# A change to a kernel

A Trainium2 kernel in Tile for eight cores. Each change is traced through the code before it is run; then its result is given, and at the end why.

## The inputs

From the reference program:

~~~python
kernel_name = 'mk_adj_ffn_d1_adj_r2_437445'
~~~

The reference program's inputs, by name, type and shape, before any split over the cores:

~~~text
x: bfloat16 [2048, 512]
adj: bfloat16 [2048, 2048]
L0_gnn_W_seq: bfloat16 [512, 512]
L0_gnn_a1: bfloat16 [32]
L0_gnn_a2: bfloat16 [32]
L0_gnn_W_out: bfloat16 [512, 512]
L0_gnn_b_out: bfloat16 [512]
L0_ffn_gate: bfloat16 [8, 512]
L0_ffn_corr_bias: bfloat16 [8]
L0_ffn_w1: bfloat16 [8, 256, 256]
L0_ffn_w2: bfloat16 [8, 256, 256]
L0_ffn_fc1_w: bfloat16 [256, 512]
L0_ffn_fc2_w: bfloat16 [512, 256]
L0_ffn_up_w: bfloat16 [2048, 512]
L0_ffn_down_w: bfloat16 [512, 2048]
~~~

## The kernel

This version passes the check below. Parts that the changes do not touch are left out, as marked.

~~~python
import contextlib
import numpy as np
import ml_dtypes
import concourse.tile as tile
import concourse.bass as bass
from concourse import mybir
from concourse.libnrt import logical_to_physical_core_id, get_dma_mask_from_physical, PhysicalAddress
A = mybir.AluOpType
ACT = mybir.ActivationFunctionType
AX = mybir.AxisListType
bf = mybir.dt.bfloat16
hf = mybir.dt.float16
f32 = mybir.dt.float32
G = [list(range(8))]
ALL = ("core_a", "core_b", "hbm")
NA = 8
NV = 16 - NA
NP = 4
IT = [(0, 96), (96, 96), (192, 64)]
SLIM = 7.5
WLIM = 2.4
def input_shard_spec():
    return {
        "x": (ALL, None),
        "adj": (ALL, None),
        "L0_ffn_up_w": (ALL, None),
        "L0_ffn_down_w": (None, ALL),
        "L0_ffn_w1": (ALL, None, None),
        "L0_ffn_w2": (ALL, None, None),
        "L0_ffn_fc1_w": (ALL, None),
        "L0_ffn_fc2_w": (ALL, None),
    }
def _consts(nc):
# ... lines 34 to 54 left out
    idx[:] = np.tile(-np.arange(8) * 2.4e-7, 2)[None]
# ... lines 56 to 63 left out
def exact_attention(tc, ins, xall, ident, Em, hid):
    nc = tc.nc
    V, S, T = nc.vector, nc.scalar, nc.tensor
    pid = V.partition_id()
    with tc.sbuf_pool(name="ex1", bufs=1) as e1, tc.psum_pool(name="exp", bufs=1) as ep:
        adjn = e1.tile([128, 2048], bf, name="exadj")
        Wb = adjn[:].rearrange("p (k d) -> p k d", k=4)
        nc.sync.dma_start(out=Wb, in_=ins["L0_gnn_W_seq"].rearrange("(k p) d -> p k d", p=128))
        W = e1.tile([128, 4, 512], f32, name="exW")
        V.tensor_copy(out=W[:], in_=Wb)
        ab = e1.tile([128, 2, 32], bf, name="exab")
        for q, nm in enumerate(("L0_gnn_a1", "L0_gnn_a2")):
            nc.sync.dma_start(out=ab[:, q, :], in_=ins[nm].rearrange("(o d) -> o d", o=1).broadcast_to([128, 32]))
        af = e1.tile([128, 2, 32], f32, name="exaf")
        V.tensor_copy(out=af[:], in_=ab[:])
        idf = e1.tile([128, 128], f32, name="exid")
        V.tensor_copy(out=idf[:], in_=ident)
        Eh = e1.tile([16, 128], f32, name="exE")
        eps = e1.tile([128, 1], f32, name="exeps")
        V.memset(eps[:], 1e-5)
        seq = e1.tile([128, 16, 512], f32, name="exseq")
        s2T = e1.tile([16, 2048], f32, name="exs2T")
        sc = e1.tile([128, 2048], f32, name="exsc")
        one = e1.tile([128, 512], f32, name="exone")
        xn = e1.tile([128, 512], f32, name="exxn")
        xnT = e1.tile([128, 4, 128], f32, name="exxnT")
        st = e1.tile([128, 6], f32, name="exst")
        mv = e1.tile([128, 2], f32, name="exmv")
        rs = e1.tile([128, 1], f32, name="exrs")
        sn = e1.tile([128, 2, 16], f32, name="exsn")
        s1 = e1.tile([128, 256], f32, name="exs1")
        den = e1.tile([128, 1], f32, name="exden")
        sh = e1.tile([128, 16, 32], f32, name="exsh")
        src = e1.tile([128, 512], bf, name="exsrc")
        y = e1.tile([128, 512], f32, name="exy")
        pT = e1.tile([128, 4, 128], f32, name="expT")
        sj = e1.tile([16, 512], f32, name="exsj")
        o = e1.tile([128, 32], f32, name="exo")
        shv = sh[:].rearrange("p a b -> p (a b)")
        ps = ep.tile([128, 4, 128], f32, name="exps")
        po = ep.tile([128, 512], f32, name="expo")
# ... lines 105 to 156 left out
def kernel(tc, ins, outs):
    nc = tc.nc
    V, S, P, T, Y = nc.vector, nc.scalar, nc.gpsimd, nc.tensor, nc.sync
    c_a, c_r, c_b, c_f0, c_f1, c_i = _consts(nc)
    c_f = [c_f0, c_f0, c_f1]
    with tc.sbuf_pool(name="w", bufs=1) as w:
# ... lines 163 to 165 left out
        def wt(shape, dt, name):
            return w.tile(shape, dt, name=name)
        def wa(shape, dt, name):
            return attp.tile(shape, dt, name=name)
        def wp(shape, dt, name):
            return prep.tile(shape, dt, name=name)
        warm = wt([128, 512], bf, "warm")
        ca = wt([128, 256], bf, "ca")
        xt = wt([128, 2, 512], bf, "xt")
# ... lines 175 to 179 left out
        ones = wt([128, 128], bf, "ones")
        epsc = wt([128, 1], f32, "epsc")
        identh = wt([128, 128], hf, "identh")
        B8 = wt([128, 8, 3328], bf, "B8")
        gT = wt([128, 4, 8], bf, "gT")
        xall = wt([128, 8, 2, 512], bf, "xall")
        xm1 = wt([128, 2, 512], f32, "xm1")
        hid = wt([128, 2, 512], hf, "hid")
        bad = wt([128, 4], f32, "bad")
        mw = wt([128, 2], f32, "mw")
        badh = wt([128, 1], bf, "badh")
# ... lines 191 to 194 left out
        wn_up = wp([128, 2, 512], bf, "wn_up")
        wn_dn = wp([128, 4, 256], bf, "wn_dn")
        wn_1 = wp([128, 2, 256], bf, "wn_1")
        wn_2 = wp([128, 2, 256], bf, "wn_2")
        wn_f1 = wp([32, 512], bf, "wn_f1")
        wn_f2 = wp([64, 256], bf, "wn_f2")
        gate = wp([8, 512], bf, "gate")
        xT0 = wp([128, 4, 256], bf, "xT0")
        WT = wp([128, 4, 512], bf, "WT")
# ... lines 204 to 207 left out
        At = [wa([n + 32, 2048], bf, f"At{k}") for k, (_, n) in enumerate(IT)]
        D = [wa([n + 32, NA * n], hf, f"D{k}") for k, (_, n) in enumerate(IT)]
        adjT = wa([128, 16, 256], bf, "adjT")
        VSl = [wa([128, 546], hf, f"VSl{t}") for t in range(2)]
        TVl = [wa([128, 33 * NA], hf, f"TVl{t}") for t in range(2)]
        VS8 = [wa([128, 8, 546], hf, f"VS8{t}") for t in range(2)]
        TV8 = [wa([128, 8, 33 * NA], hf, f"TV8{t}") for t in range(2)]
        Tn = wa([32, 256], bf, "Tn")
        Bl = wa([128, 3328], bf, "Bl")
        R = wa([128, NV, 256], hf, "R")
        ident = ca[:, 0:128]
        maskA = ca[:, 128:256].rearrange("p (k c) -> p k c", k=4)
        E = Em[:].rearrange("p (h c) -> p h c", h=16)
        manual = contextlib.ExitStack()
        manual.enter_context(tc.manual_schedule())
        with tc.psum_pool(name="pre", bufs=5) as pre, \
                tc.psum_pool(name="adp", bufs=3) as adp:
            dps = adp.tile([128, 512], f32, name="dps", tag="atp")
            def pt(shape, dt, name):
                return pre.tile(shape, dt, name=name, tag="pre")
            def idle(n, cols=512):
                for _ in range(n):
                    T.matmul(dps[:, 0:cols], lhsT=warm[:, 0:128], rhs=warm[:, 0:cols], start=True, stop=True)
            V.memset(warm[:], 0.0)
            S.dma_start(out=ca[:], in_=c_a[:, :])
            Y.dma_start(out=xt[:], in_=ins["x"].rearrange("(t p) d -> p t d", p=128))
            wsv = ins["L0_gnn_W_seq"].rearrange("(k p) d -> p k d", p=128)
            S.dma_start(out=Wseq[:, 0:2], in_=wsv[:, 0:2])
# ... lines 236 to 240 left out
            P.dma_start(out=av[:, 1:2], in_=ins["L0_gnn_a2"].rearrange("(p o) -> p o", o=1))
            P.memset(ones[:], 1.0)
            for k, (i0, n) in enumerate(IT):
                Y.dma_start(out=At[k][0:n, :], in_=ins["adj"][i0:i0 + n, :])
            Y.dma_start(out=Em[:], in_=c_b[:, :])
            for k, (i0, n) in enumerate(IT):
                Y.dma_start(out=D[k][n:n + 32, :], in_=c_f[k][:, :])
            Y.dma_start(out=wn_up[:], in_=ins["L0_ffn_up_w"].rearrange("(t p) d -> p t d", p=128))
            Y.dma_start(out=wn_dn[:], in_=ins["L0_ffn_down_w"].rearrange("(t p) f -> p t f", p=128))
            Y.dma_start(out=wn_1[:], in_=ins["L0_ffn_w1"][0].rearrange("(t p) f -> p t f", p=128))
            Y.dma_start(out=wn_2[:], in_=ins["L0_ffn_w2"][0].rearrange("(t p) f -> p t f", p=128))
            Y.dma_start(out=wn_f1[:], in_=ins["L0_ffn_fc1_w"][:, :])
            Y.dma_start(out=wn_f2[:], in_=ins["L0_ffn_fc2_w"][:, :])
            Y.dma_start(out=gate[:], in_=ins["L0_ffn_gate"][:, :])
            Y.dma_start(out=Wout[:], in_=ins["L0_gnn_W_out"].rearrange("(k p) d -> p k d", p=128))
            Y.dma_start(out=bout[:], in_=ins["L0_gnn_b_out"].rearrange("(o d) -> o d", o=1))
            Y.dma_start(out=cbias[:], in_=ins["L0_ffn_corr_bias"].rearrange("(o d) -> o d", o=1).broadcast_to([128, 8]))
            Y.dma_start(out=negidx[:], in_=c_i[:, :])
            coll = tc.collective(
                replica_groups=G,
                shared_outs=[a[n:n + 32, :] for a, (_, n) in zip(At, IT)] + [v[:] for v in VS8] + [v[:] for v in TV8],
                sems=8,
            )
            with coll as cc:
                V.tensor_copy(out=identh[:], in_=ident)
                V.memset(VSl[0][:, 545:546], 0.0)
                V.memset(VSl[1][:, 545:546], 0.0)
                st = [wp([128, 6], f32, f"st{t}") for t in range(2)]
                mv = [wp([128, 2], f32, f"mv{t}") for t in range(2)]
                nm = [wp([128, 1], f32, f"nm{t}") for t in range(2)]
# ... lines 271 to 273 left out
                for t in range(2):
                    for dt in range(4):
                        T.transpose(xps[t][:, dt, :], xt[:, t, dt * 128:(dt + 1) * 128], ident)
                    S.copy(out=xT0[:, :, t * 128:(t + 1) * 128], in_=xps[t][:])
                P.tensor_scalar(out=xm1[:], in0=xt[:], scalar1=-1.0, scalar2=None, op0=A.add)
                for t in range(2):
                    V.bn_stats(out=st[t][:], in_=xt[:, t, :])
                for t in range(2):
                    V.bn_aggr(out=mv[t][:], in_=st[t][:])
# ... lines 283 to 288 left out
                idle(4, 256)
                wps = [pt([128, 2, 512], bf, f"wtp{kk}") for kk in range(2)]
                for dt in range(4):
                    for kt in range(4):
                        T.transpose(wps[kt // 2][:, kt % 2, dt * 128:(dt + 1) * 128], Wseq[:, dt, kt * 128:(kt + 1) * 128], ident)
                arep = pt([128, 2], f32, "arep")
                T.matmul(arep[:], lhsT=Rep[:], rhs=av[:], start=True, stop=True)
                acol = wp([128, 2], f32, "acol")
                Ab = wp([128, 4, 32], bf, "Ab")
                S.copy(out=WT[:, 0, :], in_=wps[0][:, 0, :])
                V.tensor_copy(out=WT[:, 2, :], in_=wps[1][:, 0, :])
                S.copy(out=WT[:, 1, :], in_=wps[0][:, 1, :])
                V.tensor_copy(out=WT[:, 3, :], in_=wps[1][:, 1, :])
                V.tensor_copy(out=acol[:], in_=arep[:])
                for q in range(2):
                    V.tensor_scalar(out=Ab[:, :, q * 16:q * 16 + 16], in0=maskA[:, :, q * 16:q * 16 + 16], scalar1=acol[:, q:q + 1], scalar2=None, op0=A.mult)
                csp = pt([128, 512], f32, "csp")
                for dt in range(4):
                    T.matmul(csp[:], lhsT=ones[:], rhs=Wseq[:, dt, :], start=(dt == 0), stop=(dt == 3))
                S.copy(out=cs[:], in_=csp[:])
                sq = wp([128, 512], f32, "sq")
                cn = wp([128, 4], f32, "cn")
                for kt in range(3):
                    S.activation(out=sq[:], in_=WT[:, kt, :], func=ACT.Square, accum_out=cn[:, kt:kt + 1])
# ... lines 313 to 320 left out
                sps = []
                def seq_mm(t):
                    sp = pt([128, 512], f32, f"sp{t}")
                    for dt in range(4):
                        T.matmul(sp[:], lhsT=xT0[:, dt, t * 128:(t + 1) * 128], rhs=Wseq[:, dt, :], start=(dt == 0), stop=(dt == 3))
                    sps.append(sp)
                seq_mm(0)
                cwp_ = pt([128, 32], f32, "cwp_")
                for q in range(2):
                    for dt in range(4):
                        T.matmul(cwp_[:], lhsT=ones[:], rhs=Wa[:, q, dt, :], start=(q + dt == 0), stop=(q + dt == 4))
                snp = pt([128, 2, 32], f32, "snp")
                for t in range(2):
# ... lines 334 to 336 left out
                seq_mm(1)
                V.scalar_tensor_tensor(out=seq[0][:], in0=cs[:], scalar=nm[0][:, 0:1], in1=sps[0][:], op0=A.mult, op1=A.add)
                csa = wp([128, 32], f32, "csa")
                S.copy(out=csa[:], in_=cwp_[:])
                ss = [wp([128, 32], f32, f"ss{t}") for t in range(2)]
                tf = [wp([128, 16], f32, f"tf{t}") for t in range(2)]
# ... lines 343 to 347 left out
                for t in range(2):
                    V.scalar_tensor_tensor(out=ss[t][:], in0=csa[:], scalar=nm[t][:, 0:1], in1=snp[:, t, :], op0=A.mult, op1=A.add)
                for t in range(2):
                    V.tensor_scalar(out=ss[t][:], in0=ss[t][:], scalar1=rs[t][:, 0:1], scalar2=None, op0=A.mult)
# ... lines 352 to 355 left out
                for t in range(2):
                    S.activation(out=VSl[t][:, 528:544], in_=ss[t][:, 16:32], func=ACT.Exp, scale=0.8)
                    S.activation(out=vsv[t][:, :, 32], in_=ss[t][:, 16:32], func=ACT.Exp, scale=0.2)
                for t in range(2):
                    S.activation(out=rh[t][:], in_=ss[t][:, 0:16], func=ACT.Exp, scale=-0.8)
                ap = []
                adj_todo = [(q, jj, k) for q in range(4) for jj in range(4) for k in range(3)]
                def adj_mm(n):
                    for _ in range(n):
                        q, jj, k = adj_todo.pop(0)
                        if len(ap) <= q:
                            ap.append(adp.tile([128, 4, 256], bf, name="atp", tag="atp"))
                        j, (i0, m) = q * 4 + jj, IT[k]
                        T.transpose(ap[q][:, jj, i0:i0 + m], At[k][0:m, j * 128:(j + 1) * 128], ident[0:m, 0:m])
                def adj_copy(q, eng):
                    eng(out=adjT[:, q * 4:q * 4 + 4, :], in_=ap[q][:])
                adj_mm(10)
                for t in range(2):
                    V.tensor_scalar(out=tb[t][:, 0], in0=tf[t][:], scalar1=-1.0, scalar2=None, op0=A.mult)
                tTp = pt([32, 256], bf, "tTp")
                for t in range(2):
                    V.scalar_tensor_tensor(out=tb[t][:, 1], in0=tf[t][:], scalar=-1.0, in1=tb[t][:, 0], op0=A.mult, op1=A.subtract)
                    T.transpose(tTp[:, t * 128:(t + 1) * 128], tb[t][:].rearrange("p a b -> p (a b)"), ident)
                V.tensor_scalar(out=v2r[0][:], in0=v2[0][:], scalar1=rs[0][:, 0:1], scalar2=None, op0=A.mult)
                S.copy(out=Tn[:], in_=tTp[:])
                inc_t = 0
                for k, (i0, n) in enumerate(IT):
                    inc_t += cc.remote_dma_broadcast_einops(
                        At[k][n:n + 32, :].rearrange("p (r f) -> p r f", r=8), Tn[:], remote_sem=cc.sems[0],
                        repeat="R p f -> S p R f")
                rTp = pt([16, 256], hf, "rTp")
                for t in range(2):
                    T.transpose(rTp[:, t * 128:(t + 1) * 128], rh[t][:], identh[:])
                S.copy(out=rT[:], in_=rTp[:])
                adj_mm(14)
                adj_copy(0, S.copy)
                inc = []
                for t in range(2):
                    if t:
                        V.scalar_tensor_tensor(out=seq[1][:], in0=cs[:], scalar=nm[1][:, 0:1], in1=sps[1][:], op0=A.mult, op1=A.add)
                        V.tensor_scalar(out=v2r[1][:], in0=v2[1][:], scalar1=rs[1][:, 0:1], scalar2=None, op0=A.mult)
                    V.tensor_tensor(out=vsv[t][:, :, 0:32], in0=seq[t][:].rearrange("p (h e) -> p h e", e=32),
                                    in1=v2r[t][:, :, None].broadcast_to([128, 16, 32]), op=A.mult)
                    V.tensor_reduce(out=VSl[t][:, 544:545], in_=ss[t][:], axis=AX.X, op=A.max, apply_absolute_value=True)
                    inc.append(cc.remote_dma_broadcast_einops(VS8[t][:], VSl[t][:], remote_sem=cc.sems[1 + t], repeat="R p f -> S p R f"))
                rp = pt([128, 3, 16], hf, "rp")
                for k, (i0, n) in enumerate(IT):
                    T.transpose(rp[0:n, k, :], rT[:, i0:i0 + n], identh[0:16, 0:16])
                for k, (i0, n) in enumerate(IT):
                    V.tensor_copy(out=rn[0:n, k, :], in_=rp[0:n, k, :])
                def diag(k, eng):
                    i0, n = IT[k]
                    eng.tensor_tensor(out=D[k][0:n, :].rearrange("p (h i) -> p h i", h=NA),
                                      in0=identh[0:n, None, 0:n].broadcast_to([n, NA, n]),
                                      in1=rn[0:n, k, 0:NA][:, :, None].broadcast_to([n, NA, n]), op=A.mult)
                diag(0, V)
                diag(1, P)
                for hh in range(0, NV, 2):
                    m = min(2, NV - hh)
                    ps = pt([128, 2, 256], f32, f"Rp{hh}")
                    for q in range(m):
                        T.matmul(ps[:, q, :], lhsT=E[:, NA + hh + q, :], rhs=rT[:], start=True, stop=True)
                    S.copy(out=R[:, hh:hh + m, :], in_=ps[:, 0:m, :])
                for t in range(2):
                    V.tensor_tensor(out=TVl[t][:].rearrange("p (h e) -> p h e", e=33), in0=vsv[t][:, 0:NA, :],
                                    in1=VSl[t][:, 528:528 + NA][:, :, None].broadcast_to([128, NA, 33]), op=A.mult)
                    inc.append(cc.remote_dma_broadcast_einops(TV8[t][:], TVl[t][:], remote_sem=cc.sems[3 + t], repeat="R p f -> S p R f"))
                diag(2, P)
                adj_copy(1, V.tensor_copy)
                adj_mm(12)
                adj_copy(2, S.copy)
                adj_mm(12)
                adj_copy(3, V.tensor_copy)
                S.activation(out=sq[:], in_=WT[:, 3, :], func=ACT.Square, accum_out=cn[:, 3:4])
                V.tensor_reduce(out=mw[:, 0:1], in_=cn[:], axis=AX.X, op=A.max)
                V.tensor_scalar(out=bad[:, 2:3], in0=mw[:, 0:1], scalar1=WLIM, scalar2=None, op0=A.is_gt)
                cc.wait_inc(cc.sems[0], inc_t, acquire=[a[n:n + 32, :] for a, (_, n) in zip(At, IT)])
                cc.wait_inc(cc.sems[1], inc[0], acquire=[VS8[0][:]])
                cc.wait_inc(cc.sems[2], inc[1], acquire=[VS8[1][:]])
                cc.wait_inc(cc.sems[3], inc[2], acquire=[TV8[0][:]])
                cc.wait_inc(cc.sems[4], inc[3], acquire=[TV8[1][:]])
        with tc.psum_pool(name="acc", bufs=1, reuse_waits="tile") as accp, \
                tc.psum_pool(name="z", bufs=2, reuse_waits="tile") as zp, tc.psum_pool(name="wtr", bufs=1, reuse_waits="tile") as wtr, \
                tc.sbuf_pool(name="pb", bufs=2, reuse_waits="tile") as pb:
            acc = [accp.tile([128, 495], f32, name=f"acc{k}") for k in range(2)]
            accl = accp.tile([128, 3, 33], f32, name="accl")
            for a_ in (acc[0][:], acc[1][:], accl[:].rearrange("p a b -> p (a b)")):
                T.matmul(a_, lhsT=warm[:, 0:128], rhs=warm[:, 0:a_.shape[1]], start=True, stop=False, skip_group_check=True)
            def accum(it, h0, h1, lhsT, rhs):
                out = accl[:, it, :] if h0 == 15 else acc[it][:, h0 * 33:h1 * 33]
                T.matmul(out, lhsT=lhsT, rhs=rhs, start=False, stop=True, skip_group_check=True)
            def tr_block(dst, pairs, n, eng):
                ps = wtr.tile([128, 1024], bf, name="wtr")
                for (c0, src, kp) in pairs:
                    T.transpose(ps[:, c0:c0 + kp], src, ident[0:kp, 0:kp])
                eng(out=dst, in_=ps[:, 0:n])
            def weights(i):
                if i == 0:
                    tr_block(Bl[:, 0:1024], [(dt * 256 + ft * 128, wn_up[:, ft, dt * 128:(dt + 1) * 128], 128) for dt in range(4) for ft in range(2)], 1024, S.copy)
                elif i == 1:
                    tr_block(Bl[:, 1024:2048], [(ft * 512 + dt * 128, wn_dn[:, dt, ft * 128:(ft + 1) * 128], 128) for dt in range(4) for ft in range(2)], 1024, V.tensor_copy)
                elif i == 2:
                    pr = [(lt * 256 + nt * 128, wn_1[:, nt, lt * 128:(lt + 1) * 128], 128) for nt in range(2) for lt in range(2)]
                    pr += [(512 + nt * 256 + lt * 128, wn_2[:, lt, nt * 128:(nt + 1) * 128], 128) for nt in range(2) for lt in range(2)]
                    tr_block(Bl[:, 2048:3072], pr, 1024, S.copy)
                elif i == 3:
                    pr = [(dt * 32, wn_f1[:, dt * 128:(dt + 1) * 128], 32) for dt in range(4)]
                    pr += [(128 + lt * 64, wn_f2[:, lt * 128:(lt + 1) * 128], 64) for lt in range(2)]
                    tr_block(Bl[:, 3072:3328], pr, 256, V.tensor_copy)
                    return cb8.remote_dma_broadcast_einops(B8[:], Bl[:], remote_sem=cb8.sems[0], repeat="R p f -> S p R f")
                elif i == 4:
                    ps = wtr.tile([128, 4, 8], bf, name="wtr")
                    for dt in range(4):
                        T.transpose(ps[:, dt, :], gate[:, dt * 128:(dt + 1) * 128], ident[0:8, 0:8])
                    V.tensor_copy(out=gT[:], in_=ps[:])
            order = [(t, r) for t in range(2) for r in range(8)]
            NS = len(order)
            lin = [(t, r, it) for t, r in order for it in range(2)]
            prev = None
            for n_ in range(NS):
                chunks = [[], [], []]
                if prev is not None:
                    pm_, tp, rp_ = prev
                    vec = [(it, h) for it in range(2) for h in range(NA + NP, 16)]
                    chunks = [vec, [(0, h) for h in range(NA)], [(1, h) for h in range(NA)] + [(it, h) for it in range(2) for h in range(NA, NA + NP)]]
                if n_ < NS:
                    t, r = order[n_]
                    jt = r * 2 + t
                    Pm = pb.tile([128, 16, 256], hf, name="Pm")
                    Q = pb.tile([128, NV, 256], hf, name="Q")
                    for hh in range(NV):
                        tcol = 528 + NA + hh
                        V.tensor_scalar(out=Q[:, hh, :], in0=R[:, hh, :], scalar1=VS8[t][:, r, tcol:tcol + 1], scalar2=None, op0=A.max)
                        if hh == NP - 1:
                            P.tensor_tensor(out=Pm[:, NA:NA + NP, :], in0=Q[:, 0:NP, :], in1=adjT[:, jt, None, :].broadcast_to([128, NP, 256]), op=A.mult)
                    V.tensor_tensor(out=Pm[:, NA + NP:16, :], in0=Q[:, NP:, :], in1=adjT[:, jt, None, :].broadcast_to([128, NV - NP, 256]), op=A.mult)
                for k, (i0, n) in enumerate(IT):
                    if n_ < NS:
                        z = zp.tile([128, 1024], f32, name="z")
                        tot = NA * n
                        for c0 in range(0, tot, 512):
                            c1 = min(tot, c0 + 512)
                            T.matmul(z[:, c0:c1], lhsT=At[k][:, jt * 128:(jt + 1) * 128], rhs=D[k][:, c0:c1], start=True, stop=True)
                        S.activation(out=Pm[:, 0:NA, i0:i0 + n], in_=z[:, 0:tot].rearrange("p (h i) -> p h i", h=NA), func=ACT.Relu)
                    if prev is not None:
                        for it, h in chunks[k]:
                            accum(it, h, h + 1, pm_[:, h, it * 128:it * 128 + 128], VS8[tp][:, rp_, h * 33:(h + 1) * 33])
                    if n_ >= 3 and k < 2:
                        for _ in range(1 + (n_ >= 10 and k == 0)):
                            if lin:
                                tl, rl, it = lin.pop(0)
                                accum(it, 0, NA, adjT[:, rl * 2 + tl, it * 128:it * 128 + 128], TV8[tl][:, rl, :])
                if n_ in (0, 1, 2):
                    weights(n_)
                if n_ == 2:
                    bcoll = tc.collective(replica_groups=G, shared_outs=[B8[:], xall[:]], sems=2)
                    cb8 = bcoll.__enter__()
                    inc_x = cb8.remote_dma_broadcast_einops(
                        xall[:].rearrange("p r t d -> p r (t d)"), xt[:].rearrange("p t d -> p (t d)"), remote_sem=cb8.sems[1], repeat="R p f -> S p R f")
                    inc_b = weights(3)
                    weights(4)
                if n_ == 14:
                    rv = nc.values_load(flag[0:1, 0:1], min_val=0, max_val=1024)
                if n_ == 3:
                    for it in range(2):
                        for j in range(16):
                            T.matmul(accl[:, 2, 1 + it:2 + it], lhsT=adjT[:, j, it * 128:it * 128 + 128], rhs=ones[:, 0:1], start=False, stop=True, skip_group_check=True)
                if n_ == 5:
                    V.tensor_scalar(out=bad[:, 0:2], in0=accl[:, 2, 1:3], scalar1=0.5, scalar2=None, op0=A.is_lt)
                if n_ == 10:
                    sx = wt([128, 2], f32, "sx")
                    for tt in range(2):
                        V.tensor_reduce(out=sx[:, tt:tt + 1], in_=VS8[tt][:, :, 544], axis=AX.X, op=A.max)
                    V.tensor_scalar(out=mw[:], in0=sx[:], scalar1=SLIM, scalar2=None, op0=A.is_gt)
                    V.tensor_tensor(out=bad[:, 3:4], in0=mw[:, 0:1], in1=mw[:, 1:2], op=A.add)
                    V.tensor_reduce(out=mw[:, 0:1], in_=bad[:], axis=AX.X, op=A.add)
                    V.tensor_copy(out=badh[:], in_=mw[:, 0:1])
                if n_ == 11:
                    T.matmul(accl[0:1, 2, 0:1], lhsT=badh[:], rhs=ones[:, 0:1], start=False, stop=True, skip_group_check=True)
                if n_ == 12:
                    V.tensor_copy(out=flag[:], in_=accl[0:1, 2, 0:1])
                prev = (Pm, t, r)
            pm_, tp, rp_ = prev
            for it in range(2):
                for tl, rl, i2 in [l for l in lin if l[2] == it]:
                    accum(it, 0, NA, adjT[:, rl * 2 + tl, it * 128:it * 128 + 128], TV8[tl][:, rl, :])
                for h in list(range(NA + NP, 16)) + list(range(NA + NP)):
                    accum(it, h, h + 1, pm_[:, h, it * 128:it * 128 + 128], VS8[tp][:, rp_, h * 33:(h + 1) * 33])
            rc = [wt([128, 16], f32, f"rc{it}") for it in range(2)]
            for it in range(2):
                av_ = acc[it][:].rearrange("p (h e) -> p h e", e=33)
                V.reciprocal(out=rc[it][:, 15:16], in_=accl[:, it, 32:33])
                V.reciprocal(out=rc[it][:, 0:15], in_=av_[:, :, 32])
                hv = hid[:, it, :].rearrange("p (h e) -> p h e", e=32)
                V.tensor_scalar(out=hv[:, 15, :], in0=accl[:, it, 0:32], scalar1=rc[it][:, 15:16], scalar2=None, op0=A.mult)
                V.tensor_tensor(out=hv[:, 0:15, :], in0=av_[:, :, 0:32], in1=rc[it][:, 0:15, None].broadcast_to([128, 15, 32]), op=A.mult)
        manual.close()
        cb8.wait_inc(cb8.sems[0], inc_b, acquire=[B8[:]])
        cb8.wait_inc(cb8.sems[1], inc_x, acquire=[xall[:]])
        bcoll.__exit__(None, None, None)
        pre_scope.close()
        att_scope.close()
        with tc.If(rv > 0):
            exact_attention(tc, ins, xall, ident, Em, hid)
        postp = att_scope.enter_context(tc.sbuf_pool(name="postsb", bufs=1, reuse_waits="tile"))
        rot = att_scope.enter_context(tc.sbuf_pool(name="rot", bufs=3, reuse_waits="tile"))
        def wq(shape, dt, name):
            return postp.tile(shape, dt, name=name)
# ... lines 564 to 576 left out
        with tc.psum_pool(name="ptr", bufs=2, reuse_waits="tile") as ptr, tc.psum_pool(name="ppw", bufs=2, reuse_waits="tile") as ppw, \
                tc.psum_pool(name="pup", bufs=3, reuse_waits="tile") as pup, tc.psum_pool(name="psm", bufs=1, reuse_waits="tile") as psm, \
                tc.manual_schedule(engines={mybir.EngineType.PE, mybir.EngineType.Activation, mybir.EngineType.DVE, mybir.EngineType.Pool}):
            dp2 = psm.tile([128, 512], f32, name="dps2", tag="sm")
            def idle(n, cols=256):
                for _ in range(n):
                    T.matmul(dp2[:, 0:cols], lhsT=warm[:, 0:128], rhs=warm[:, 0:cols], start=True, stop=True)
            pw = [ppw.tile([128, 512], f32, name="pw", tag="pw") for _ in range(2)]
            ex = [rot.tile([128, 512], f32, name="ex") for _ in range(2)]
# ... lines 586 to 588 left out
            for t in range(2):
                T.matmul(pw[t][:], lhsT=ones[0:1, :], rhs=bout[:], start=True, stop=False)
            for t in range(2):
                ps = ptr.tile([128, 4, 128], hf, name="tr", tag="tr")
                for k in range(4):
                    T.transpose(ps[:, k, :], hid[:, t, k * 128:(k + 1) * 128], identh[:])
                (V.tensor_copy if t else S.copy)(out=hidT[:, :, t * 128:(t + 1) * 128], in_=ps[:])
            idle(3)
            for t in range(2):
                for k in range(4):
                    T.matmul(pw[t][:], lhsT=hidT[:, k, t * 128:(t + 1) * 128], rhs=Wout[:, k, :], start=False, stop=(k == 3))
                S.activation(out=ex[t][:], in_=pw[t][:], func=ACT.Exp)
            for k in range(4):
                P.tensor_copy(out=f1T[:, k, :].rearrange("p (r l) -> p r l", r=8), in_=B8[:, :, 3072 + k * 32:3072 + k * 32 + 32])
            def residual(t, part):
                if part == 0:
                    V.scalar_tensor_tensor(out=ex[t][:], in0=ex[t][:], scalar=1.0, in1=xm1[:, t, :], op0=A.min, op1=A.add)
                elif part == 1:
                    V.scalar_tensor_tensor(out=x1[:, t, :], in0=pw[t][:], scalar=0.0, in1=ex[t][:], op0=A.max, op1=A.add)
                elif part == 2:
                    V.bn_stats(out=st[t][:], in_=x1[:, t, :])
                    V.bn_aggr(out=mv[t][:], in_=st[t][:])
                    S.activation(out=rs[t][:], in_=mv[t][:, 1:2], func=ACT.Ln, bias=epsc[:, 0:1], scale=1.0)
                    S.activation(out=rs[t][:], in_=rs[t][:], func=ACT.Exp, scale=-0.5)
                else:
                    V.tensor_scalar(out=xh[:, t, :], in0=x1[:, t, :], scalar1=mv[t][:, 0:1], scalar2=rs[t][:, 0:1], op0=A.subtract, op1=A.mult)
            def x_transpose(t):
                ps = ptr.tile([128, 4, 128], hf, name="tr", tag="tr")
                for k in range(4):
                    T.transpose(ps[:, k, :], xh[:, t, k * 128:(k + 1) * 128], identh[:])
                S.copy(out=xT[:, :, t * 128:(t + 1) * 128], in_=ps[:])
# ... lines 620 to 632 left out
            for t in range(2):
                xf = rot.tile([128, 512], f32, name="xf")
                P.tensor_scalar(out=xf[:], in0=x1[:, t, :], scalar1=mv[t][:, 0:1], scalar2=rs[t][:, 0:1], op0=A.subtract, op1=A.mult)
                P.tensor_tensor(out=xl[:, t, :], in0=xf[:], in1=xh[:, t, :], op=A.subtract)
            lp = pup.tile([128, 2, 256], f32, name="up", tag="up")
# ... lines 638 to 641 left out
            def up_group(m):
                ps = pup.tile([128, 2, 256], f32, name="up", tag="up")
                for ft in range(2):
                    for k in range(4):
                        T.matmul(ps[:, ft, :], lhsT=B8[:, m, k * 256 + ft * 128:k * 256 + ft * 128 + 128], rhs=xT[:, k, :], start=(k == 0), stop=(k == 3))
                ru = rot.tile([128, 512], bf, name="ru")
                S.activation(out=ru[:], in_=ps[:].rearrange("p a b -> p (a b)"), func=ACT.Relu)
                V.tensor_tensor(out=hs[:, 2 * m:2 * m + 2, :].rearrange("p a b -> p (a b)"), in0=ru[:], in1=ru[:], op=A.mult)
            def expert_up(e):
                ps = pup.tile([128, 2, 256], f32, name="up", tag="up")
                for nt in range(2):
                    for lt in range(2):
                        T.matmul(ps[:, nt, :], lhsT=B8[:, e, 2048 + lt * 256 + nt * 128:2048 + lt * 256 + nt * 128 + 128], rhs=lat[:, lt, :], start=(lt == 0), stop=(lt == 1))
                ru = rot.tile([128, 2, 256], bf, name="ru2")
                S.activation(out=ru[:], in_=ps[:], func=ACT.Relu)
                V.tensor_tensor(out=he[:, e, :, :], in0=ru[:], in1=ru[:], op=A.mult)
            lgp = psm.tile([128, 2, 8], f32, name="lgp", tag="sm")
            for m in range(4):
                up_group(m)
            for t in range(2):
                ps = ptr.tile([128, 4, 128], hf, name="tr", tag="tr")
# ... lines 663 to 666 left out
            for t in range(2):
                for k in range(4):
                    T.matmul(lgp[:, t, :], lhsT=xT[:, k, t * 128:(t + 1) * 128], rhs=gT[:, k, :], start=(k == 0), stop=False)
                for k in range(4):
                    T.matmul(lgp[:, t, :], lhsT=xlT[:, k, t * 128:(t + 1) * 128], rhs=gT[:, k, :], start=False, stop=(k == 3))
            def routing_steps(result):
                def sm(shape, name, dt=f32):
                    return wq(shape, dt, name)
                en = sm([128, 16], "en")
# ... lines 676 to 763 left out
            cps = [ppw.tile([128, 256], f32, name="pw", tag="pw") for lt in range(2)]
            def weigh(e2):
                ps = ptr.tile([128, 2, 256], f32, name="cwbp", tag="tr")
                for q in range(2):
                    T.matmul(ps[:, q, :], lhsT=E[0:8, e2 * 2 + q, :], rhs=cwT[:], start=True, stop=True)
                S.copy(out=cwb[:, e2 * 2:e2 * 2 + 2, :], in_=ps[:])
                for q in range(2):
                    e = e2 * 2 + q
                    V.tensor_tensor(out=he[:, e], in0=he[:, e], in1=cwb[:, e, None, :].broadcast_to([128, 2, 256]), op=A.mult)
            def expert_down(e):
                for lt in range(2):
                    for nt in range(2):
                        T.matmul(cps[lt][:], lhsT=B8[:, e, 2560 + nt * 256 + lt * 128:2560 + nt * 256 + lt * 128 + 128], rhs=he[:, e, nt, :],
                                 start=(e == 0 and nt == 0), stop=(e == 7 and nt == 1))
            pieces = [(0, 0, 512), (1, 0, 256), (1, 256, 384), (1, 384, 512)]
            ops = {}
            def shared_down(i, m0, m1):
                t, d0, d1 = pieces[i]
                if i not in ops:
                    ops[i] = pup.tile([128, 512], f32, name="up", tag="up")
                for m in range(m0, m1):
                    c = 1024 + (m % 2) * 512
                    T.matmul(ops[i][:, 0:d1 - d0], lhsT=hs[:, m, t * 128:(t + 1) * 128], rhs=B8[:, m // 2, c + d0:c + d1], start=(m == 0), stop=False)
            shared_down(0, 0, 16)
            cwp = psm.tile([8, 2, 128], bf, name="cwp", tag="sm")
# ... lines 789 to 805 left out
            with tc.collective(replica_groups=G, shared_outs=[xall[:]], sems=4) as c2:
                for i, (t, d0, d1) in enumerate(pieces):
# ... lines 808 to 814 left out
                    for arm in tc.SwitchCoreId([mybir.EngineType.Pool], n=128):
# ... lines 816 to 820 left out
                        if r == 0:
                            c2.wait_inc(c2.sems[i], total, acquire=[xall[:, :, t, d0:d1]])
                    Y.dma_start(out=outs[0].rearrange("(r t p) d -> p t r d", p=128, r=8, t=2)[:, t, :, d0:d1], in_=xall[:, :, t, d0:d1])
        att_scope.close()
~~~

## The check

Each version is built for the chip and then run in the instruction-level simulator with its race detector on. The run must end, and the outputs must be finite and agree with the reference within bounds. A version can fail by a data race, a semaphore race, a deadlock, NaN or inf, wrong values, a read of memory that it has not written, or a refusal by the build. The simulator fills memory that was never written with NaN and refuses most reads of bytes that still belong to an earlier tile. Tile gives a tile its slot at its first write; tiles of one tag take their slots in the order in which the code first writes them, while other ready work may be reordered; a deadlock over slots is found when the kernel is built.

## Change 1, to the kernel above

~~~diff
--- before.py
+++ after.py
@@ -258,10 +258,11 @@
             Y.dma_start(out=negidx[:], in_=c_i[:, :])
             coll = tc.collective(
                 replica_groups=G,
-                shared_outs=[a[n:n + 32, :] for a, (_, n) in zip(At, IT)] + [v[:] for v in VS8] + [v[:] for v in TV8],
+                shared_outs=[a[n:n + 32, :] for a, (_, n) in zip(At, IT)] + [v[:] for v in VS8] + [v[:] for v in TV8] + [B8[:], xall[:]],
                 sems=8,
             )
-            with coll as cc:
+            cc = coll.__enter__()
+            if True:
                 V.tensor_copy(out=identh[:], in_=ident)
                 V.memset(VSl[0][:, 545:546], 0.0)
                 V.memset(VSl[1][:, 545:546], 0.0)
@@ -359,17 +360,19 @@
                 for t in range(2):
                     S.activation(out=rh[t][:], in_=ss[t][:, 0:16], func=ACT.Exp, scale=-0.8)
                 ap = []
-                adj_todo = [(q, jj, k) for q in range(4) for jj in range(4) for k in range(3)]
+                adj_todo = [(q, jj, k) for q in range(8) for jj in range(2) for k in range(3)]
                 def adj_mm(n):
                     for _ in range(n):
                         q, jj, k = adj_todo.pop(0)
                         if len(ap) <= q:
-                            ap.append(adp.tile([128, 4, 256], bf, name="atp", tag="atp"))
-                        j, (i0, m) = q * 4 + jj, IT[k]
-                        T.transpose(ap[q][:, jj, i0:i0 + m], At[k][0:m, j * 128:(j + 1) * 128], ident[0:m, 0:m])
+                            ap.append(adp.tile([128, 2, 256], f32, name="atp", tag="atp"))
+                        j, (i0, m) = q * 2 + jj, IT[k]
+                        T.matmul(ap[q][:, jj, i0:i0 + m], lhsT=At[k][0:m, j * 128:(j + 1) * 128], rhs=ident[0:m, 0:m], start=True, stop=True)
                 def adj_copy(q, eng):
-                    eng(out=adjT[:, q * 4:q * 4 + 4, :], in_=ap[q][:])
-                adj_mm(10)
+                    eng(out=adjT[:, q * 2:q * 2 + 2, :], in_=ap[q][:])
+                adj_mm(12)
+                adj_copy(0, S.copy)
+                adj_copy(1, S.copy)
                 for t in range(2):
                     V.tensor_scalar(out=tb[t][:, 0], in0=tf[t][:], scalar1=-1.0, scalar2=None, op0=A.mult)
                 tTp = pt([32, 256], bf, "tTp")
@@ -387,8 +390,9 @@
                 for t in range(2):
                     T.transpose(rTp[:, t * 128:(t + 1) * 128], rh[t][:], identh[:])
                 S.copy(out=rT[:], in_=rTp[:])
-                adj_mm(14)
-                adj_copy(0, S.copy)
+                adj_mm(12)
+                adj_copy(2, S.copy)
+                adj_copy(3, S.copy)
                 inc = []
                 for t in range(2):
                     if t:
@@ -421,14 +425,13 @@
                                     in1=VSl[t][:, 528:528 + NA][:, :, None].broadcast_to([128, NA, 33]), op=A.mult)
                     inc.append(cc.remote_dma_broadcast_einops(TV8[t][:], TVl[t][:], remote_sem=cc.sems[3 + t], repeat="R p f -> S p R f"))
                 diag(2, P)
-                adj_copy(1, V.tensor_copy)
                 adj_mm(12)
-                adj_copy(2, S.copy)
+                adj_copy(4, V.tensor_copy)
+                adj_copy(5, S.copy)
                 adj_mm(12)
-                adj_copy(3, V.tensor_copy)
+                adj_copy(6, V.tensor_copy)
+                adj_copy(7, S.copy)
                 S.activation(out=sq[:], in_=WT[:, 3, :], func=ACT.Square, accum_out=cn[:, 3:4])
-                V.tensor_reduce(out=mw[:, 0:1], in_=cn[:], axis=AX.X, op=A.max)
-                V.tensor_scalar(out=bad[:, 2:3], in0=mw[:, 0:1], scalar1=WLIM, scalar2=None, op0=A.is_gt)
                 cc.wait_inc(cc.sems[0], inc_t, acquire=[a[n:n + 32, :] for a, (_, n) in zip(At, IT)])
                 cc.wait_inc(cc.sems[1], inc[0], acquire=[VS8[0][:]])
                 cc.wait_inc(cc.sems[2], inc[1], acquire=[VS8[1][:]])
@@ -439,39 +442,31 @@
                 tc.sbuf_pool(name="pb", bufs=2, reuse_waits="tile") as pb:
             acc = [accp.tile([128, 495], f32, name=f"acc{k}") for k in range(2)]
             accl = accp.tile([128, 3, 33], f32, name="accl")
-            for a_ in (acc[0][:], acc[1][:], accl[:].rearrange("p a b -> p (a b)")):
-                T.matmul(a_, lhsT=warm[:, 0:128], rhs=warm[:, 0:a_.shape[1]], start=True, stop=False, skip_group_check=True)
-            def accum(it, h0, h1, lhsT, rhs):
+            def accum(it, h0, h1, lhsT, rhs, first=False):
                 out = accl[:, it, :] if h0 == 15 else acc[it][:, h0 * 33:h1 * 33]
-                T.matmul(out, lhsT=lhsT, rhs=rhs, start=False, stop=True, skip_group_check=True)
-            def tr_block(dst, pairs, n, eng):
+                T.matmul(out, lhsT=lhsT, rhs=rhs, start=first, stop=True, skip_group_check=True)
+            def tr_block(pairs, n):
                 ps = wtr.tile([128, 1024], bf, name="wtr")
                 for (c0, src, kp) in pairs:
                     T.transpose(ps[:, c0:c0 + kp], src, ident[0:kp, 0:kp])
-                eng(out=dst, in_=ps[:, 0:n])
+                return ps[:, 0:n]
             def weights(i):
                 if i == 0:
-                    tr_block(Bl[:, 0:1024], [(dt * 256 + ft * 128, wn_up[:, ft, dt * 128:(dt + 1) * 128], 128) for dt in range(4) for ft in range(2)], 1024, S.copy)
-                elif i == 1:
-                    tr_block(Bl[:, 1024:2048], [(ft * 512 + dt * 128, wn_dn[:, dt, ft * 128:(ft + 1) * 128], 128) for dt in range(4) for ft in range(2)], 1024, V.tensor_copy)
-                elif i == 2:
+                    return tr_block([(dt * 256 + ft * 128, wn_up[:, ft, dt * 128:(dt + 1) * 128], 128) for dt in range(4) for ft in range(2)], 1024)
+                if i == 1:
+                    return tr_block([(ft * 512 + dt * 128, wn_dn[:, dt, ft * 128:(ft + 1) * 128], 128) for dt in range(4) for ft in range(2)], 1024)
+                if i == 2:
                     pr = [(lt * 256 + nt * 128, wn_1[:, nt, lt * 128:(lt + 1) * 128], 128) for nt in range(2) for lt in range(2)]
                     pr += [(512 + nt * 256 + lt * 128, wn_2[:, lt, nt * 128:(nt + 1) * 128], 128) for nt in range(2) for lt in range(2)]
-                    tr_block(Bl[:, 2048:3072], pr, 1024, S.copy)
-                elif i == 3:
-                    pr = [(dt * 32, wn_f1[:, dt * 128:(dt + 1) * 128], 32) for dt in range(4)]
-                    pr += [(128 + lt * 64, wn_f2[:, lt * 128:(lt + 1) * 128], 64) for lt in range(2)]
-                    tr_block(Bl[:, 3072:3328], pr, 256, V.tensor_copy)
-                    return cb8.remote_dma_broadcast_einops(B8[:], Bl[:], remote_sem=cb8.sems[0], repeat="R p f -> S p R f")
-                elif i == 4:
-                    ps = wtr.tile([128, 4, 8], bf, name="wtr")
-                    for dt in range(4):
-                        T.transpose(ps[:, dt, :], gate[:, dt * 128:(dt + 1) * 128], ident[0:8, 0:8])
-                    V.tensor_copy(out=gT[:], in_=ps[:])
+                    return tr_block(pr, 1024)
+                pr = [(dt * 32, wn_f1[:, dt * 128:(dt + 1) * 128], 32) for dt in range(4)]
+                pr += [(128 + lt * 64, wn_f2[:, lt * 128:(lt + 1) * 128], 64) for lt in range(2)]
+                pr += [(256 + dt * 8, gate[:, dt * 128:(dt + 1) * 128], 8) for dt in range(4)]
+                return tr_block(pr, 288)
             order = [(t, r) for t in range(2) for r in range(8)]
             NS = len(order)
             lin = [(t, r, it) for t, r in order for it in range(2)]
-            prev = None
+            prev, late = None, None
             for n_ in range(NS):
                 chunks = [[], [], []]
                 if prev is not None:
@@ -486,9 +481,12 @@
                     for hh in range(NV):
                         tcol = 528 + NA + hh
                         V.tensor_scalar(out=Q[:, hh, :], in0=R[:, hh, :], scalar1=VS8[t][:, r, tcol:tcol + 1], scalar2=None, op0=A.max)
+                        if hh == 1 and late is not None:
+                            late()
                         if hh == NP - 1:
                             P.tensor_tensor(out=Pm[:, NA:NA + NP, :], in0=Q[:, 0:NP, :], in1=adjT[:, jt, None, :].broadcast_to([128, NP, 256]), op=A.mult)
-                    V.tensor_tensor(out=Pm[:, NA + NP:16, :], in0=Q[:, NP:, :], in1=adjT[:, jt, None, :].broadcast_to([128, NV - NP, 256]), op=A.mult)
+                    def late(Pm=Pm, Q=Q, jt=jt):
+                        V.tensor_tensor(out=Pm[:, NA + NP:16, :], in0=Q[:, NP:, :], in1=adjT[:, jt, None, :].broadcast_to([128, NV - NP, 256]), op=A.mult)
                 for k, (i0, n) in enumerate(IT):
                     if n_ < NS:
                         z = zp.tile([128, 1024], f32, name="z")
@@ -499,28 +497,33 @@
                         S.activation(out=Pm[:, 0:NA, i0:i0 + n], in_=z[:, 0:tot].rearrange("p (h i) -> p h i", h=NA), func=ACT.Relu)
                     if prev is not None:
                         for it, h in chunks[k]:
-                            accum(it, h, h + 1, pm_[:, h, it * 128:it * 128 + 128], VS8[tp][:, rp_, h * 33:(h + 1) * 33])
+                            accum(it, h, h + 1, pm_[:, h, it * 128:it * 128 + 128], VS8[tp][:, rp_, h * 33:(h + 1) * 33], n_ == 1)
                     if n_ >= 3 and k < 2:
                         for _ in range(1 + (n_ >= 10 and k == 0)):
                             if lin:
                                 tl, rl, it = lin.pop(0)
                                 accum(it, 0, NA, adjT[:, rl * 2 + tl, it * 128:it * 128 + 128], TV8[tl][:, rl, :])
-                if n_ in (0, 1, 2):
-                    weights(n_)
-                if n_ == 2:
-                    bcoll = tc.collective(replica_groups=G, shared_outs=[B8[:], xall[:]], sems=2)
-                    cb8 = bcoll.__enter__()
-                    inc_x = cb8.remote_dma_broadcast_einops(
-                        xall[:].rearrange("p r t d -> p r (t d)"), xt[:].rearrange("p t d -> p (t d)"), remote_sem=cb8.sems[1], repeat="R p f -> S p R f")
-                    inc_b = weights(3)
-                    weights(4)
+                if n_ < 4:
+                    wps = weights(n_)
+                    if n_ < 3:
+                        (S.copy if n_ % 2 == 0 else V.tensor_copy)(out=Bl[:, n_ * 1024:n_ * 1024 + 1024], in_=wps)
+                    else:
+                        V.tensor_copy(out=Bl[:, 3072:3328], in_=wps[:, 0:256])
+                        V.tensor_copy(out=gT[:].rearrange("p k e -> p (k e)"), in_=wps[:, 256:288])
+                if n_ == 0:
+                    inc_x = cc.remote_dma_broadcast_einops(
+                        xall[:].rearrange("p r t d -> p r (t d)"), xt[:].rearrange("p t d -> p (t d)"), remote_sem=cc.sems[6], repeat="R p f -> S p R f")
+                if n_ == 4:
+                    inc_b = cc.remote_dma_broadcast_einops(B8[:], Bl[:], remote_sem=cc.sems[5], repeat="R p f -> S p R f")
                 if n_ == 14:
                     rv = nc.values_load(flag[0:1, 0:1], min_val=0, max_val=1024)
                 if n_ == 3:
                     for it in range(2):
                         for j in range(16):
-                            T.matmul(accl[:, 2, 1 + it:2 + it], lhsT=adjT[:, j, it * 128:it * 128 + 128], rhs=ones[:, 0:1], start=False, stop=True, skip_group_check=True)
-                if n_ == 5:
+                            T.matmul(accl[:, 2, 1 + it:2 + it], lhsT=adjT[:, j, it * 128:it * 128 + 128], rhs=ones[:, 0:1], start=(j == 0), stop=True, skip_group_check=True)
+                if n_ == 6:
+                    V.tensor_reduce(out=mw[:, 0:1], in_=cn[:], axis=AX.X, op=A.max)
+                    V.tensor_scalar(out=bad[:, 2:3], in0=mw[:, 0:1], scalar1=WLIM, scalar2=None, op0=A.is_gt)
                     V.tensor_scalar(out=bad[:, 0:2], in0=accl[:, 2, 1:3], scalar1=0.5, scalar2=None, op0=A.is_lt)
                 if n_ == 10:
                     sx = wt([128, 2], f32, "sx")
@@ -531,10 +534,11 @@
                     V.tensor_reduce(out=mw[:, 0:1], in_=bad[:], axis=AX.X, op=A.add)
                     V.tensor_copy(out=badh[:], in_=mw[:, 0:1])
                 if n_ == 11:
-                    T.matmul(accl[0:1, 2, 0:1], lhsT=badh[:], rhs=ones[:, 0:1], start=False, stop=True, skip_group_check=True)
+                    T.matmul(accl[0:1, 2, 0:1], lhsT=badh[:], rhs=ones[:, 0:1], start=True, stop=True, skip_group_check=True)
                 if n_ == 12:
                     V.tensor_copy(out=flag[:], in_=accl[0:1, 2, 0:1])
                 prev = (Pm, t, r)
+            late()
             pm_, tp, rp_ = prev
             for it in range(2):
                 for tl, rl, i2 in [l for l in lin if l[2] == it]:
@@ -550,9 +554,9 @@
                 V.tensor_scalar(out=hv[:, 15, :], in0=accl[:, it, 0:32], scalar1=rc[it][:, 15:16], scalar2=None, op0=A.mult)
                 V.tensor_tensor(out=hv[:, 0:15, :], in0=av_[:, :, 0:32], in1=rc[it][:, 0:15, None].broadcast_to([128, 15, 32]), op=A.mult)
         manual.close()
-        cb8.wait_inc(cb8.sems[0], inc_b, acquire=[B8[:]])
-        cb8.wait_inc(cb8.sems[1], inc_x, acquire=[xall[:]])
-        bcoll.__exit__(None, None, None)
+        cc.wait_inc(cc.sems[5], inc_b, acquire=[B8[:]])
+        cc.wait_inc(cc.sems[6], inc_x, acquire=[xall[:]])
+        coll.__exit__(None, None, None)
         pre_scope.close()
         att_scope.close()
         with tc.If(rv > 0):
~~~

### Trace

**1. Hunks in order.**
- Collective: `shared_outs` gains `B8[:], xall[:]`; it is entered by hand as `cc`, with 8 semaphores.
- Adjacency: 8 groups of 2 blocks in f32 tiles [128,2,256] of tag `atp` (`adp`, 3 slots). `T.transpose` becomes `T.matmul` against `ident`. Copies and counts are re-cut.
- The `mw`/`bad[:, 2:3]` lines leave the first scope.
- Accumulators: the three warm zeroing matmuls into `acc[0]`, `acc[1]`, `accl` are removed; `accum` takes `first`.
- `tr_block`/`weights` return PSUM; the copies move to the caller; `gate` joins the fourth block.
- `late()` defers the Vector multiply into `Pm`.
- `accum` passes `n_ == 1` as `first`.
- Broadcasts of `xt` (`cc.sems[6]`, n_=0) and `Bl` (`cc.sems[5]`, n_=4).
- The `accl[:, 2, ...]` matmuls now use `start=(j == 0)` at n_=3 and `start=True` at n_=11; the `bad` work of n_=5 moves to n_=6.
- The end waits use `cc`; `coll.__exit__` closes.

**2. Collective and semaphores.** Is any index used twice? `inc_t` uses 0, `inc` uses 1 to 4, `inc_b` 5 and `inc_x` 6; all are below 8. Each has one `wait_inc` with its own total. `B8` and `xall` are in pool `w`, apart from the attention tiles. The `xall` send reads `xt`, which nothing printed rewrites. The first printed reads of `B8` and `xall` come after the two waits.

**3. Adjacency matmuls.** A tile is 2*256*4 = 2048 bytes, one bank; `pre` 5 plus `adp` 3 gives 8 banks. For k=0, `lhsT=At[0][0:96, 128 cols]` and `rhs=ident[0:96,0:96]` give [128,96], the block transposed, written to columns 0:96; k=2 writes 192:256. Every matmul here has `start=True` and nothing accumulates afterwards. A bit-clear from a neighbour leaves data alone, so this use of `start=True` is harmless.

**4. Slots of `atp`.** `dps` takes the first slot, ap0 and ap1 the other two. The first `adj_mm(12)` fills ap0 and ap1 (6 each). ap2 needs `dps` free: are there `idle` calls afterwards? From `adj_mm(12)` to the end of the scope all lines are printed and none calls `idle`. ap3 needs `adj_copy(0, S.copy)`, already issued. The third call makes ap4, ap5 after copies 1 and 2; the fourth makes ap6, ap7 after copies 3 and 4. The count is 4*12 = 48 = 8*2*3. The copies cover `adjT` blocks 0 to 15. No wait cycle appears.

**5. `late()`.** Does deferral read the wrong slot? At n_=0 `late` is None. At n_=1, after Q(1) heads 0 and 1, Vector runs late(0), from Q(0) into Pm(0)[12:16]. Only then does PE meet chunk `vec` of Pm(0). At n_=2, Q(2) needs Q(0)'s slot, whose last readers are the Pool multiply of step 0 and late(0), issued in n_=0 and n_=1. Default arguments bind each step's tiles. After n_=15, the final `late()` precedes the tail's accumulations.

**6. Weights.** `wtr` is one bank. The fourth block has 128+128+32 = 288 columns; `wps[:, 256:288]` is 32 wide and matches `gT` as (k e). `Bl` is written at n_=0 to 3 over 0:1024, 1024:2048, 2048:3072, 3072:3328, before the broadcast at n_=4. Complete.

**7. `bad`, `mw`, `cn`.** `cn` belongs to the `prep` pool, still open at n_=6. `bad` columns 0:3 are written at n_=6 and column 3 at n_=10, before the reduction there.

**8. `acc` at n_=1.** The removed lines set the written bits of the whole accumulator width to one and the data to zero, after which every `accum` was `start=False`. Now each matmul at n_=1 carries `start=True`. Do several such groups in one bank disturb each other? The Trainium skill, on PSUM, states that a first-flag matmul clears the bits over the whole 2 KiB bank in the quadrants written, not just its own columns, and that a later unflagged matmul overwrites where the bit is clear.

`acc[0]` is 495*4 = 1980 bytes, one bank. At n_=1 its order is h=12,13,14 (k=0), h=0..7 (k=1), h=8..11 (k=2). Each clears the bits of those before it. After h=11 only columns 363:396 have set bits; all other columns hold step 0's data with clear bits. `acc[1]` likewise ends with only h=11 set.

At n_=2, `accum(0, 12, 13, ...)` has `start=False` and meets clear bits, so it overwrites step 0's sum. The same holds for h=0..10 and 12..14. The step-0 contribution (t=0, r=0: 128 source nodes) is lost in 14 of the 15 heads, in numerator and in column 32 alike. Step 2 onward accumulates on set bits. `lin` begins at n_=3 and adds correctly.

**9. `accl`.** One bank holds head 15 for both `it` and the third row. At n_=1, (1,15) clears (0,15)'s bits; step 0 of `it`=0 is lost at n_=2. At n_=3 the k loop has added step 2; then `start=(j == 0)` on `accl[:, 2, 1:2]` clears the bank's bits in all quadrants, and at n_=4 head 15 overwrites. Steps 0 to 2 are lost for both `it`. Columns 1 and 2 of the third row keep their data: the second group's clear comes after the first is complete.

At n_=11, `accl[0:1, 2, 0:1]` with `start=True` writes partition 0 and clears quadrant 0 of the bank. At n_=12 head 15 overwrites on partitions 0 to 31, so those rows retain only steps 11 to 15: 5 of 16 blocks.

**10. Is the loss masked?** `rc` normalises by a denominator with the same losses, so results stay finite unless a row has no neighbour in the remaining blocks. The adjacency density is not printed. The averages then run over the wrong node sets and enter `hid`, `pw` and the residual. The fallback flag rests on `accl[:, 2, 1:3]`, `cn` and the `VS8` maxima, none of which sees this loss. `skip_group_check=True` leaves no group check on those matmuls.

**11. Same-bank races.** Do the moved readers collide with PE? `bad` at n_=6 reads `accl` while PE accumulates head 15 there, but Tile orders same-bank accesses within a tensor. The read of the third row is preserved.

**12. Weighing.** Slots, semaphores, deferral and weights close. The missing zeroing does not: bank-wide clearing drops partial sums on every schedule, in every head except 11, and worst in head 15 on partitions 0 to 31. Wrong finite values are the expected first failure. NaN from an empty denominator would need a sparse adjacency. The remaining doubt is how closely the simulator's clear follows the bank rule, and how wide the bounds are.

Verdict before the run: it gives wrong values (chance of passing: 20 in 100).

### Result

The version produced NaN or inf.

~~~text
concourse.bass_interp.WorkerFailure: Worker process crashed during simulation: 2 (exit code 1), 3 (exit code 1), 4 (exit code 1), 6 (exit code 1)
Worker 2 raised bass_rust.NonfiniteError: rc0_1527 has 1 nonfinite elements, 0.78125%
(The other workers' errors are in this exception's `raised`, and on stderr.)
~~~

## Trying a fix

Step 9 found it. `rc0_1527` fits the head-15 reciprocal of `accl[:, 0, 32:33]`: 0.78125% of 128 elements is one row. Its surviving blocks likely hold no neighbour, so the denominator is zero. Steps 8 and 9 also cover the same slip in `acc`.

~~~diff
--- before.py
+++ after.py
@@ -498,5 +498,5 @@
                     if prev is not None:
                         for it, h in chunks[k]:
-                            accum(it, h, h + 1, pm_[:, h, it * 128:it * 128 + 128], VS8[tp][:, rp_, h * 33:(h + 1) * 33], n_ == 1)
+                            accum(it, h, h + 1, pm_[:, h, it * 128:it * 128 + 128], VS8[tp][:, rp_, h * 33:(h + 1) * 33], n_ == 1 and (h == NA + NP or (it, h) == (0, 15)))
                     if n_ >= 3 and k < 2:
                         for _ in range(1 + (n_ >= 10 and k == 0)):
@@ -521,5 +521,5 @@
                     for it in range(2):
                         for j in range(16):
-                            T.matmul(accl[:, 2, 1 + it:2 + it], lhsT=adjT[:, j, it * 128:it * 128 + 128], rhs=ones[:, 0:1], start=(j == 0), stop=True, skip_group_check=True)
+                            T.matmul(accl[:, 2, 1 + it:2 + it], lhsT=adjT[:, j, it * 128:it * 128 + 128], rhs=ones[:, 0:1], start=False, stop=True, skip_group_check=True)
                 if n_ == 6:
                     V.tensor_reduce(out=mw[:, 0:1], in_=cn[:], axis=AX.X, op=A.max)
@@ -535,5 +535,5 @@
                     V.tensor_copy(out=badh[:], in_=mw[:, 0:1])
                 if n_ == 11:
-                    T.matmul(accl[0:1, 2, 0:1], lhsT=badh[:], rhs=ones[:, 0:1], start=True, stop=True, skip_group_check=True)
+                    T.matmul(accl[0:1, 2, 0:1], lhsT=badh[:], rhs=ones[:, 0:1], start=False, stop=True, skip_group_check=True)
                 if n_ == 12:
                     V.tensor_copy(out=flag[:], in_=accl[0:1, 2, 0:1])
~~~

Each of the three banks gets one `start=True`, on its first matmul: heads 12 of both `it`, and (0, 15) for `accl`. All 128 partitions are covered, so every later column first meets clear bits, overwrites, then adds. The warm matmuls stay removed. The risk is that the simulator treats an unflagged first write to a column as a read of unwritten or foreign bytes; a hidden race is less likely. Chance of passing: 82 in 100.

The patched version passed the check.

The run confirms the flag rule for all three banks together; none was run alone, and the patched version was not run on a chip. It cures the fault and gives up only the extra start flags; the warm matmuls stay removed. The message counts one nonfinite element at 0.78125%, so 128 elements were counted, as many as only the head-15 reciprocal has; that this row's denominator was zero is inferred, since its value is not printed. The literals `h == NA + NP` and `(0, 15)` depend on the order of `chunks`.

## Why change 1 failed

The deciding rule is the PSUM page's of the Trainium skill: a start-flagged matmul clears the written bits of the whole 2 KiB bank in the quadrants written, and an unflagged one overwrites where the bit is clear. Before the change the warm matmuls were each bank's only flagged ones. On a chip this does harm: the page gives the clearing as measured on trn2, so sums are lost there too, with no error raised.

The trace in hindsight. Steps 8 and 9 reach the cause, and their counts hold: head 11 is last in both `acc` banks, 13 blocks of head 15 survive n_=3, and 5 survive n_=11 in quadrant 0. The ranking failed. Step 10 says "results stay finite unless a row has no neighbour in the remaining blocks", and step 12 sets that aside because it "would need a sparse adjacency". Dense rows were thereby assumed without support.

The printed code pointed the other way. `scalar1=0.5 ... op0=A.is_lt` on neighbour counts guards against rows with none even over all 2048 nodes. The loss leaves 640 nodes for partitions 0 to 31 of both `it`, 64 rows on each of eight cores, so one empty row among 512 is enough, and the reciprocal comes before any output is compared. The density itself is not printed, so a nonfinite value was not certain. Step 12's "NaN" should also read inf, from a reciprocal of zero.

Step 11's read order is not contradicted. The trace named no second fault outside this rule, and the patched version passed with flags alone changed.

To carry over. When a zeroing matmul over a shared PSUM bank is replaced by start flags, list every flagged matmul in that bank and what each clear drops. If a lost sum is a denominator, ask whether any row can become empty, since inf is met before wrong outputs.
